# A change to a kernel

A Trainium2 kernel in raw Bass. Each change is traced through the code before it is run; then its result is given, and at the end why.

## The inputs

From the reference program:

~~~python
kernel_name = 'mk_conv_seq_d2_conv_nchw256_r2_6fe9de'
~~~

The reference program's inputs, by name, type and shape:

~~~text
x: float32 [8, 128, 32, 32]
L0_conv_norm_w: float32 [128]
L0_conv_norm_b: float32 [128]
L0_conv_wq: float32 [128, 128]
L0_conv_bq: float32 [128]
L0_conv_wk: float32 [128, 128]
L0_conv_bk: float32 [128]
L0_conv_wv: float32 [128, 128]
L0_conv_bv: float32 [128]
L0_conv_wp: float32 [128, 128]
L0_conv_bp: float32 [128]
L1_conv_w1: float32 [49, 32]
L1_conv_b1: float32 [32]
L1_conv_w2: float32 [32, 3]
L1_conv_b2: float32 [3]
L1_conv_wr: float32 [128, 128]
~~~

## The kernel

This version passes the check below. Parts that the changes do not touch are left out, as marked.

~~~python
from contextlib import ExitStack
import numpy as np
import concourse.bass as bass
from concourse import mybir
F32 = mybir.dt.float32
F32R = mybir.dt.float32r
ALU = mybir.AluOpType
ACT = mybir.ActivationFunctionType
AX = mybir.AxisListType
B, C, SIDE = 8, 128, 32
N = SIDE * SIDE
P = 128
HALF = 512
TILES = N // P
GROUPS = 16
GN_EPS = 1e-6
SCALE = float(C) ** -0.5
TAPS = 7
NK = TAPS * TAPS
KEPS = 1e-8
NZ = 7
CH = 16 * NZ
NF = (NK + 1) // 2
UA = 2 * CH + 2 * NF
UB = 4 * NZ
UR = UA + TILES * UB
UW = TILES * UA + UB
HID = 32
T_U1, T_U2, T_PR, T_EX, T_COS = 0, HALF, 2 * HALF, 2 * HALF + 2 * P, 2 * HALF + 2 * P + 2 * CH
T_END = T_COS + N
# ... lines 31 to 102 left out
M_EYE, M_AVG, M_MASK, M_SEL = 0, P, 2 * P, 2 * P + 16
M_XY = M_SEL + NF
M_ONES = M_XY + 2
M_MEAN = M_ONES + NK
M_TR = M_MEAN + 1
M_END = M_TR + NK
ML_P2, ML_P, ML_ABS, ML_BIG, ML_TINY, ML_RB = 0, 1, 3, 5, 6, 7
ML_S, ML_A, ML_SQ, ML_N2, ML_NR = 8, 10, 12, 14, 15
ML_M, ML_D, ML_GE, ML_SC, ML_SGN, ML_NN, ML_RN = 16, 17, 18, 20, 22, 23, 24
ML_UV, ML_LAM, ML_L2, ML_E, ML_K, ML_RS = 25, 27, 28, 29, 30, 31
GAM = 2 * NZ * CH
def attention_filter_kernel(nc, x, norm_w, norm_b, wq, bq, wk, bk, wv, bv, wp, bp, w1, b1, w2, b2,
# ... lines 115 to 117 left out
    with ExitStack() as ctx:
        def sb(name, shape, dt=F32):
            return ctx.enter_context(nc.sbuf_tensor(name, shape, dt))
        def sem(name):
            return ctx.enter_context(nc.semaphore(name))
        X = sb("X", [P, B * N])
        T = sb("T", [P, N])
        HNH, HNL = sb("HNH", [P, N], F32R), sb("HNL", [P, N], F32R)
        QH, QL = sb("QH", [P, N], F32R), sb("QL", [P, N], F32R)
        KH, KL = sb("KH", [P, N], F32R), sb("KL", [P, N], F32R)
        VH, VL = sb("VH", [P, TILES, P], F32R), sb("VL", [P, TILES, P], F32R)
        E = sb("E", [P, 4 * N])
        ETH = sb("ETH", [P, 2 * TILES * HALF], F32R)
        ETL = sb("ETL", [P, 2 * TILES * HALF], F32R)
        XTH, XTL = sb("XTH", [P, TILES, P], F32R), sb("XTL", [P, TILES, P], F32R)
        R = sb("R", [P, B * UR])
        ANH, ANL = sb("ANH", [P, UW], F32R), sb("ANL", [P, UW], F32R)
        SYN = sb("SYN", [P, T_END])
        MISC = sb("MISC", [P, M_END])
        WRAW = E[:, 0:5 * P].rearrange("p (i c) -> p i c", i=5)
        WT = E[:, 5 * P:9 * P].rearrange("p (i c) -> p i c", i=4)
        WPT = E[:, 9 * P:10 * P]
        WH, WL = sb("WH", [P, 4, P], F32R), sb("WL", [P, 4, P], F32R)
        VEC = sb("VEC", [P, 6])
        BQS, BVP = sb("BQS", [P, 1]), sb("BVP", [P, 1])
        STAT = sb("STAT", [P, B, 12])
        MV = sb("MV", [P, B, 2])
        GM, GD, GS = sb("GM", [P, B]), sb("GD", [P, B]), sb("GS", [P, B])
        GA, GB, GP = sb("GA", [P, B]), sb("GB", [P, B]), sb("GP", [P, 1])
        GP2, NR0 = sb("GP2", [P, 1]), sb("NR0", [P, 1])
        NMX, RS, RI = sb("NMX", [P, 2]), sb("RS", [P, 4]), sb("RI", [P, 4])
        W1, B1, W2 = sb("W1", [NK, HID]), sb("B1", [HID, 1]), sb("W2", [HID, 3])
        W2R, B2 = sb("W2R", [HID, 3, NK]), sb("B2", [NK, 3])
        C25, W1S, HIDV = sb("C25", [NF, B]), sb("W1S", [NF, HID]), sb("HIDV", [HID, B])
        ML = sb("ML", [NK, 33, B])
        MSQ, MS2 = T[:, 0:2 * B * NF], T[:, 2 * B * NF:3 * B * NF]
        MAB = T[:, 5 * P:5 * P + B * NF]
        K = sb("K", [NK, 2 * B])
        G3S = sb("G3S", [NK, P])
        PS = ctx.enter_context(nc.psum_tensor("PS", [P, 8 * HALF], F32))
        eye = MISC[:, M_EYE:M_EYE + P]
        avg = MISC[:, M_AVG:M_AVG + P]
        QI, KI, VI, RI_ = 0, 1, 2, 3
        def s_bank(t):
            return PS[:, (t % 2) * N:(t % 2 + 1) * N]
        def bank(i, n=HALF, parts=P):
            return PS[0:parts, i * HALF:i * HALF + n]
        ET_BANK, PV_BANK, MISC_BANK = 4, 6, 7
        at = [0]
        def carve(n):
            a = at[0]
            at[0] += n
            return ETH[:, a:a + n], ETL[:, a:a + n]
        SYH, SYL = carve(T_END)
        RTH, RTL = carve(4 * P)
        V3H, V3L = carve(P)
        VTH, VTL = carve(4 * P)
        GH, GL = carve(4 * CH)
        ZH, ZL = carve(N)
        KBH, KBL = carve(P)
        GAMS, GAM3S = E[0:NK, 0:GAM], E[0:NK, GAM:GAM + NK * NK]
        KHAT, KX, ZF, GF = E[:, 0:N], E[:, N:2 * N], E[:, 2 * N:3 * N], E[:, 3 * N:3 * N + 4 * CH]
        RST = T[:, 0:4 * P]
        R3S = T[0:NK, 4 * P:5 * P]
        GC = T[0:CH, 5 * P:5 * P + B * 4 * NZ]
        G3C = E[0:NK, 3 * N + 4 * CH:3 * N + 4 * CH + B * NK]
        names = """d_x0 d_xs d_w d_vec d_misc d_ana d_syn d_mlp d_gam d_out
            p_wt p_bvp p_w1s v_w1s a_root p_gn1 p_gn2 v_wt v_wpt v_wpv v_bvp v_bqs v_wl a_wh v_st v_gn g_gn a_ah g_al v_w2r
            v_t a_hh g_hl p_q a_qh v_ql p_k a_kh v_kl p_s v_mx a_exp v_ri g_scl p_tr a_hi v_lo
            p_pv v_x1 g_x1 p_xt a_xh v_xl p_v a_vh v_vl p_u a_ur
            v_m2 a_mag p_c25 v_c25 p_hid v_hid p_par v_ml v_n2 a_nr a_lam v_ex a_ex p_sum v_k p_kt p_g g_one v_g g_sl a_sh
            g_rst p_rt a_rth v_rtl p_r3 a_r3 v_g3s p_v3 a_v3h v_v3l v_gf a_gh v_gl p_vt a_vth v_vtl
            a_kbh v_kbl p_kh a_kh2 g_kx p_z v_z a_zh g_zl p_o v_o""".split()
        s = {n: sem(n) for n in names}
        block = ctx.enter_context(nc.Block())
        def passes(hi1, lo1, hi2, lo2):
            return ((hi1, hi2), (hi1, lo2), (lo1, hi2))
        def attention(run, eng):
            run(0, True, False, True)
            with eng.Fori(1, B - 1) as b:
                run(b, True, True, True)
            run(B - 1, True, True, False)
            run(B, False, True, False)
        def synthesis(first, step, eng):
            first()
            step(0, 3)
            with eng.Fori(1, B - 3) as i:
                step(i, 3)
            for i in range(B - 3, B):
                step(i, B - 1 - i)
        def is_later(n):
            return not isinstance(n, int) or n > 0
        @block.sync
        def _(sp):
            sp.dma_start(X[:, 0:N], x_v[0]).then_inc(s["d_x0"], 16)
            sp.dma_start(MISC[:], misc).then_inc(s["d_misc"], 16)
            for i, w in enumerate((wq, wk, wv, wp, wr)):
                sp.dma_start(WRAW[:, i, :], w).then_inc(s["d_w"], 16)
            for b in range(1, B):
                sp.dma_start(X[:, b * N:(b + 1) * N], x_v[b]).then_inc(s["d_xs"], 16)
            sp.dma_start(SYN[:], syn).then_inc(s["d_syn"], 16)
            sp.wait_ge(s["p_tr"], 2 * TILES * B)
            sp.dma_start(GAMS, gam).then_inc(s["d_gam"], 16)
            sp.dma_start(GAM3S, gam3).then_inc(s["d_gam"], 16)
            with sp.Fori(0, B) as b:
                sp.wait_ge(s["v_o"], 2 * b + 2)
                sp.dma_start(out_v[:, bass.ds(b, 1), :], X[:, bass.ds(b * N, N)])\
                    .then_inc(s["d_out"], 16)
            sp.wait_ge(s["d_out"], 16 * B)
        @block.tensor
        def _(pe):
            def mm(o, a, b_, start, stop):
                return pe.matmul(o, a, b_, start=start, stop=stop)
            pe.wait_ge(s["d_misc"], 16)
# ... lines 232 to 237 left out
            mm(bank(PV_BANK)[:, 0:P], WRAW[:, 2, :], WPT, True, True)
            mm(bank(PV_BANK)[:, P:P + 1], WPT, VEC[:, 4:5], True, True).then_inc(s["p_bvp"], 1)
            def group_norm(cols, n):
                lo, hi = cols
                pe.wait_ge(s["v_gn"], 6 * n + 1)
                mm(bank(PV_BANK)[:, 256:256 + hi - lo], avg, MV[:, lo:hi, 0], True, True)\
                    .then_inc(s["p_gn1"], 1)
                pe.wait_ge(s["v_gn"], 6 * n + 3)
                mm(bank(PV_BANK)[:, 288:288 + hi - lo], avg, GD[:, lo:hi], True, True)\
                    .then_inc(s["p_gn2"], 1)
            pe.wait_ge(s["v_bvp"], 1)
            group_norm((0, 1), 0)
            def project(w, bias_sem, base):
                for h in range(2):
                    o = PS[:, base + h * HALF:base + (h + 1) * HALF]
                    for n, (a, r) in enumerate(passes(WH[:, w, :], WL[:, w, :],
                                                      HNH[:, h * HALF:(h + 1) * HALF],
                                                      HNL[:, h * HALF:(h + 1) * HALF])):
                        ins = mm(o, a, r, n == 0, n == 2)
                    ins.then_inc(s[bias_sem], 1)
            def scores(b, t):
                q0 = slice(t * P, (t + 1) * P)
                for n, (a, r) in enumerate(passes(QH[:, q0], QL[:, q0], KH, KL)):
                    for h in range(2):
                        ins = mm(s_bank(t)[:, h * HALF:(h + 1) * HALF], a,
                                 r[:, h * HALF:(h + 1) * HALF], n == 0, n == 2)
                ins.then_inc(s["p_s"], 1)
            def transposes(b, t, after_first=True):
                pe.wait_ge(s["g_scl"], TILES * b + t + 1)
                for k in range(2):
                    if after_first:
                        pe.wait_ge(s["v_lo"], 2 * (TILES * b + t) + k - 1)
                    for j in range(4):
                        c0 = (t % 4) * N + (4 * k + j) * P
                        ins = pe.transpose(bank(ET_BANK + k)[:, j * P:(j + 1) * P],
                                           E[:, c0:c0 + P], eye)
                    ins.then_inc(s["p_tr"], 1)
            def values(b, h, c, first=False):
                if c == 0:
                    pe.wait_ge(s["v_lo"], 16 * b + 8 * h + 8)
                    if not first:
                        pe.wait_ge(s["v_x1"], 2 * b + h)
                if h == 0 and c == 0:
                    pe.wait_ge(s["v_vl"], 2 * b + 1)
                if h == 0 and c == 2:
                    pe.wait_ge(s["v_vl"], 2 * b + 2)
                for j in (2 * c, 2 * c + 1):
                    e0 = (h * TILES + j) * HALF
                    for n, (a, r) in enumerate(passes(VH[:, j, :], VL[:, j, :],
                                                      ETH[:, e0:e0 + HALF], ETL[:, e0:e0 + HALF])):
                        ins = mm(bank(PV_BANK), a, r, j == 0 and n == 0, j == TILES - 1 and n == 2)
                if c == 3:
                    ins.then_inc(s["p_pv"], 1)
            def x1_transposes(p, h):
                pe.wait_ge(s["v_x1"], 2 * p + h + 1)
                for j in range(4):
                    c0 = h * HALF + j * P
                    ins = pe.transpose(bank(MISC_BANK)[:, j * P:(j + 1) * P], T[:, c0:c0 + P], eye)
                ins.then_inc(s["p_xt"], 1)
            def project_v(b, h):
                for j in range(4):
                    t0 = (4 * h + j) * P
                    for n, (a, r) in enumerate(passes(HNH[:, t0:t0 + P], HNL[:, t0:t0 + P],
                                                      WH[:, VI, :], WL[:, VI, :])):
                        ins = mm(bank(MISC_BANK)[:, j * P:(j + 1) * P], a, r, n == 0, n == 2)
                ins.then_inc(s["p_v"], 1)
# ... lines 304 to 319 left out
            def image(b, cur, prev, nxt):
# ... lines 321 to 331 left out
                for t in range(TILES):
                    if cur:
# ... lines 334 to 341 left out
                        if t >= 2:
                            transposes(b, t - 2, after_first=prev or t > 2)
                    if prev:
                        if t == 0 and not cur:
                            transposes(p, 6)
                            values(p, 0, 2)
# ... lines 348 to 350 left out
                        if t == 2:
                            values(p, 1, 0)
                            if cur:
                                pe.wait_ge(s["a_ur"], b)
                            else:
# ... lines 356 to 358 left out
                            values(p, 1, 1)
                        if t == 4:
                            values(p, 1, 2)
                        if t == 5:
                            values(p, 1, 3)
                    if cur:
                        if t == 4:
                            if prev:
                                pe.wait_ge(s["v_xl"], 2 * p + 1)
                            project_v(b, 0)
                        if t == 5:
                            pe.wait_ge(s["v_vl"], 2 * b + 1)
                            project_v(b, 1)
                            if not prev:
                                group_norm((1, B), 1)
                    if t == 6:
                        if prev:
                            if cur:
                                pe.wait_ge(s["v_vl"], 2 * b + 2)
                            else:
                                pe.wait_ge(s["v_xl"], 2 * p + 1)
                            x1_transposes(p, 1)
                        if cur:
                            if not prev:
                                pe.wait_ge(s["v_gn"], 12)
                            values(b, 0, 0, first=not prev)
                    if t == 7:
                        if prev:
                            analysis(p)
                        if cur:
                            values(b, 0, 1)
            attention(image, pe)
            A, D = bank(6), bank(7)
            pe.wait_ge(s["v_x1"], 2 * B)
            pe.wait_ge(s["d_mlp"], 16 * 4)
            mm(A[0:NF, 128:128 + HID], MISC[0:NK, M_SEL:M_SEL + NF], W1[:], True, True)\
                .then_inc(s["p_w1s"], 1)
            pe.wait_ge(s["a_mag"], 1)
            for b in range(B):
                ins = mm(A[0:NF, b:b + 1], MAB[:, b * NF:(b + 1) * NF],
                         MISC[:, M_MEAN:M_MEAN + 1], True, True)
            ins.then_inc(s["p_c25"], 1)
            pe.wait_ge(s["v_c25"], 1)
            mm(D[0:HID, 0:B], W1S[:], C25[:], True, True).then_inc(s["p_hid"], 1)
            pe.wait_ge(s["v_hid"], 1)
            for j in range(3):
                ins = mm(A[0:NK, 32 + j * B:32 + (j + 1) * B], W2R[:, j, :], HIDV[:], True, True)
            ins.then_inc(s["p_par"], 1)
            def rt(n, again):
                pe.wait_ge(s["g_rst"], 2 * n + 2)
                if again:
                    pe.wait_ge(s["v_rtl"], n)
                for i in range(4):
                    ins = pe.transpose(bank(4)[0:CH, i * P:(i + 1) * P],
                                       RST[:, i * CH:(i + 1) * CH], eye)
                ins.then_inc(s["p_rt"], 1)
            def r3(n):
                pe.wait_ge(s["v_rtl"], n + 1)
                m = 0
                for c in range(2):
                    w = slice(T_PR + c * P, T_PR + (c + 1) * P)
                    d_ = slice((2 + c) * P, (3 + c) * P)
                    for a, r in passes(SYH[0:CH, w], SYL[0:CH, w], RTH[0:CH, d_], RTL[0:CH, d_]):
                        ins = mm(bank(5)[:, 0:P], a, r, m == 0, m == 5)
                        m += 1
                ins.then_inc(s["p_r3"], 1)
            def v3(n):
                pe.wait_ge(s["a_r3"], n + 1)
                pe.wait_ge(s["v_g3s"], n + 1)
                mm(bank(5)[:, P:2 * P], G3S[:], R3S, True, True).then_inc(s["p_v3"], 1)
            def vt(n):
                pe.wait_ge(s["v_v3l"], n + 1)
                pe.wait_ge(s["v_gl"], n + 1)
                for i in range(4):
# ... lines 433 to 435 left out
                    if i >= 2:
                        w = slice(T_EX + (i - 2) * CH, T_EX + (i - 1) * CH)
                        jobs += passes(SYH[0:NK, w], SYL[0:NK, w], V3H[0:NK, :], V3L[0:NK, :])
                    for m, (a, r) in enumerate(jobs):
                        ins = mm(bank(6)[0:CH, d_], a, r, m == 0, m == len(jobs) - 1)
                ins.then_inc(s["p_vt"], 1)
            def khat(n, h, again):
                if h == 0:
                    pe.wait_ge(s["v_kbl"], n + 1)
                if again:
                    pe.wait_ge(s["a_kh2"], 2 * n + h - 1)
                w = slice(T_COS + h * HALF, T_COS + (h + 1) * HALF)
                for m, (a, r) in enumerate(passes(KBH[0:NK, :], KBL[0:NK, :],
                                                  SYH[0:NK, w], SYL[0:NK, w])):
                    ins = mm(bank(2 + h), a, r, m == 0, m == 2)
                ins.then_inc(s["p_kh"], 1)
            def z(b, h):
                pe.wait_ge(s["v_vtl"], b + 1)
                jobs = []
                d_ = slice((2 + h) * P, (3 + h) * P)
                for a, r in passes(VTH[0:CH, d_], VTL[0:CH, d_], SYH[0:CH, T_U2:T_U2 + HALF],
                                   SYL[0:CH, T_U2:T_U2 + HALF]):
                    jobs.append((bank(h), a, r))
                w = slice(T_U1 + h * 256, T_U1 + (h + 1) * 256)
                grid = bank(h).rearrange("c (h w) -> c h w", w=SIDE)
                for i in range(2):
                    d_ = slice(i * P, (i + 1) * P)
                    for a, r in passes(VTH[0:CH, d_], VTL[0:CH, d_], SYH[0:CH, w], SYL[0:CH, w]):
                        jobs.append((grid[:, :, 16 * i:16 * (i + 1)], a,
                                     r.rearrange("c (h w) -> c h w", w=16)))
                for m, (o, a, r) in enumerate(jobs):
                    ins = mm(o, a, r, m == 0, m == len(jobs) - 1)
                ins.then_inc(s["p_z"], 1)
            def mix(b, h):
                pe.wait_ge(s["g_zl"], 2 * b + h + 1)
                if h == 1 or is_later(b):
                    pe.wait_ge(s["v_o"], 2 * b + h)
                d_ = slice(h * HALF, (h + 1) * HALF)
                for m, (a, r) in enumerate(passes(WH[:, RI_, :], WL[:, RI_, :], ZH[:, d_], ZL[:, d_])):
                    ins = mm(bank(7), a, r, m == 0, m == 2)
                ins.then_inc(s["p_o"], 1)
            def kernel_and_borders():
                pe.wait_ge(s["a_ex"], 1)
                mm(A[0:NK, 64:64 + B], MISC[0:NK, M_ONES:M_ONES + NK], ML[:, ML_K, :], True, True)\
                    .then_inc(s["p_sum"], 1)
                pe.wait_ge(s["v_k"], 1)
                pe.wait_ge(s["d_gam"], 32)
                mm(D[0:NK, 128:128 + B], MISC[0:NK, M_TR:M_TR + NK], K[:, 0:B], True, True)\
                    .then_inc(s["p_kt"], 1)
                for i in range(NK):
                    mm(bank(4)[0:NK, i * B:(i + 1) * B], GAM3S[:, i * NK:(i + 1) * NK],
                       K[:, 0:B], True, True)
                pe.wait_ge(s["v_k"], 2)
                pe.wait_ge(s["a_r3"], 1)
                for i in range(2 * NZ):
                    ins = mm(bank(5)[0:CH, i * 2 * B:(i + 1) * 2 * B],
                             GAMS[:, i * CH:(i + 1) * CH], K[:], True, True)
                ins.then_inc(s["p_g"], 1)
            def first():
                rt(0, False)
                r3(0)
                kernel_and_borders()
                khat(0, 0, False)
                pe.wait_ge(s["v_g"], 3)
                v3(0)
                khat(0, 1, False)
                vt(0)
                rt(1, True)
            def step(i, more):
                z(i, 0)
                z(i, 1)
                if more:
                    r3(i + 1)
                    khat(i + 1, 0, True)
                    v3(i + 1)
                    khat(i + 1, 1, True)
                mix(i, 0)
                if more:
                    vt(i + 1)
                mix(i, 1)
                if more > 1:
                    rt(i + 2, True)
            synthesis(first, step, pe)
        @block.scalar
        def _(act):
            for i, v in enumerate((norm_w, norm_b, bq, bk, bv, bp)):
                act.dma_start(VEC[:, i:i + 1], v.rearrange("(c a) -> c a", a=1))\
                    .then_inc(s["d_vec"], 16)
            act.dma_start(R[:, 0:UW], ana).then_inc(s["d_ana"], 16)
            act.dma_start(W1[:], w1).then_inc(s["d_mlp"], 16)
            act.dma_start(B1[:], b1.rearrange("(c a) -> c a", a=1)).then_inc(s["d_mlp"], 16)
            act.dma_start(W2[:], w2).then_inc(s["d_mlp"], 16)
            act.dma_start(B2[:], b2.rearrange("(a c) -> a c", a=1).broadcast_to([NK, 3]))\
                .then_inc(s["d_mlp"], 16)
            act.wait_ge(s["v_wpv"], 1)
            act.activation(WH[:], WT, ACT.Copy).then_inc(s["a_wh"], 1)
            def hn_hi(b):
                act.wait_ge(s["v_t"], b + 1)
                act.activation(HNH[:], T[:], ACT.Copy).then_inc(s["a_hh"], 1)
            hn_hi(0)
            act.wait_ge(s["d_ana"], 16)
            act.activation(ANH[:, 0:UA], R[:, 0:UA], ACT.Copy).then_inc(s["a_ur"], 1)
            act.activation(ANH[:, UA:UW], R[:, UA:UW], ACT.Copy).then_inc(s["a_ah"], 1)
            def project_hi(dst, base, bias, done, out_sem, b):
                for h in range(2):
                    act.wait_ge(s[done], 2 * b + h + 1)
                    act.activation(dst[:, h * HALF:(h + 1) * HALF],
                                   PS[:, base + h * HALF:base + (h + 1) * HALF], ACT.Identity,
                                   bias=bias).then_inc(s[out_sem], 1)
            def exp(b, t):
                act.wait_ge(s["v_mx"], TILES * b + t + 1)
                act.activation(E[:, (t % 4) * N:(t % 4 + 1) * N], s_bank(t), ACT.Exp,
                               bias=NMX[:, t % 2:t % 2 + 1],
                               accum_out=RS[:, t % 4:t % 4 + 1]).then_inc(s["a_exp"], 1)
            def et_hi(b, t):
                h, i = t // 4, t % 4
                et = ETH[:, :].rearrange("p (h j n) -> p h j n", h=2, j=TILES)
                for k in range(2):
                    act.wait_ge(s["p_tr"], 2 * (TILES * b + t) + k + 1)
                    act.activation(et[:, h, 4 * k:4 * k + 4, i * P:(i + 1) * P],
                                   bank(ET_BANK + k).rearrange("p (j n) -> p j n", j=4),
                                   ACT.Copy).then_inc(s["a_hi"], 1)
            def misc_hi(dst, done, n, out_sem):
                act.wait_ge(s[done], n)
                act.activation(dst, bank(MISC_BANK).rearrange("p (j n) -> p j n", j=4), ACT.Copy)\
                    .then_inc(s[out_sem], 1)
            def image(b, cur, prev, nxt):
                p = b - 1
                if not cur:
                    act.wait_ge(s["g_one"], 3)
                    act.activation(NR0[:], GP2[:], ACT.Sqrt).then_inc(s["a_root"], 1)
                if cur:
                    if not prev:
                        act.wait_ge(s["v_bqs"], 1)
                    project_hi(QH, 0, BQS[:, 0:1], "p_q", "a_qh", b)
                    project_hi(KH, N, VEC[:, 3:4], "p_k", "a_kh", b)
                for t in range(TILES):
                    if prev and t == 0:
                        et_hi(p, 6)
                    if cur and t >= 2:
                        et_hi(b, t - 2)
                    if prev and t == 1:
                        et_hi(p, 7)
                    if cur:
                        exp(b, t)
                    if nxt and t == TILES - 1:
                        hn_hi(b + 1)
                    if prev:
                        if t == 2:
                            misc_hi(XTH[:, 0:4, :], "p_xt", 2 * p + 1, "a_xh")
                    if cur:
                        if t == 4:
                            misc_hi(VH[:, 0:4, :], "p_v", 2 * b + 1, "a_vh")
                        if t == 5:
                            misc_hi(VH[:, 4:8, :], "p_v", 2 * b + 2, "a_vh")
                    if prev:
                        if t == 6:
                            misc_hi(XTH[:, 4:8, :], "p_xt", 2 * p + 2, "a_xh")
                        if t == 7:
                            act.wait_ge(s["p_u"], p + 1)
                            act.activation(R[:, bass.ds(p * UR, UR)], bank(MISC_BANK, UR), ACT.Copy)\
                                .then_inc(s["a_ur"], 1)
            attention(image, act)
            act.wait_ge(s["d_syn"], 16)
            act.wait_ge(s["v_x1"], 2 * B)
            act.activation(SYH, SYN[:], ACT.Copy).then_inc(s["a_sh"], 1)
            act.wait_ge(s["v_m2"], 2)
            act.activation(MAB, MS2, ACT.Sqrt).then_inc(s["a_mag"], 1)
            def k_hi(n):
                act.wait_ge(s["v_k"], 1)
                if is_later(n):
                    act.wait_ge(s["p_kh"], 2 * n)
                act.activation(KBH[0:NK, :], K[:, bass.ds(n, 1)].broadcast_to([NK, P]), ACT.Copy)\
                    .then_inc(s["a_kbh"], 1)
            def g_hi(n):
                act.wait_ge(s["v_gf"], n + 1)
                if is_later(n):
                    act.wait_ge(s["p_vt"], n)
                act.activation(GH[0:CH, :], GF[0:CH, :], ACT.Copy).then_inc(s["a_gh"], 1)
            def khat_copy(n, h):
                act.wait_ge(s["p_kh"], 2 * n + h + 1)
                if is_later(n):
                    act.wait_ge(s["g_kx"], 2 * n + h - 1)
                act.activation(KHAT[:, h * HALF:(h + 1) * HALF], bank(2 + h), ACT.Copy)\
                    .then_inc(s["a_kh2"], 1)
            def copy(dst, src, done, n, out_sem):
                act.wait_ge(s[done], n)
                act.activation(dst, src, ACT.Copy).then_inc(s[out_sem], 1)
            def z_hi(b, h):
                d_ = slice(h * HALF, (h + 1) * HALF)
                copy(ZH[:, d_], ZF[:, d_], "v_z", 2 * b + h + 1, "a_zh")
            def rt_hi(n):
                copy(RTH[0:CH, :], bank(4, HALF, CH), "p_rt", n + 1, "a_rth")
            def r3_copy(n):
                copy(R3S, bank(5, P, NK), "p_r3", n + 1, "a_r3")
            def v3_hi(n):
                copy(V3H[0:NK, :], PS[0:NK, 5 * HALF + P:5 * HALF + 2 * P], "p_v3", n + 1, "a_v3h")
            def vt_hi(n):
                copy(VTH[0:CH, :], bank(6, HALF, CH), "p_vt", n + 1, "a_vth")
            def roots():
                act.wait_ge(s["v_n2"], 1)
                act.activation(ML[:, ML_NR, :], ML[:, ML_N2, :], ACT.Sqrt).then_inc(s["a_nr"], 1)
                act.activation(ML[:, ML_LAM, :], ML[:, ML_P2, :], ACT.Exp).then_inc(s["a_lam"], 1)
            def first():
                rt_hi(0)
                roots()
                r3_copy(0)
                act.wait_ge(s["v_ex"], 1)
                act.activation(ML[:, ML_K, :], ML[:, ML_E, :], ACT.Exp, scale=-1.0)\
                    .then_inc(s["a_ex"], 1)
                k_hi(0)
                g_hi(0)
                khat_copy(0, 0)
                v3_hi(0)
                khat_copy(0, 1)
                k_hi(1)
                vt_hi(0)
            def step(i, more):
                if more:
                    rt_hi(i + 1)
                    g_hi(i + 1)
                z_hi(i, 0)
                z_hi(i, 1)
                if more:
                    r3_copy(i + 1)
                    khat_copy(i + 1, 0)
                    v3_hi(i + 1)
                    khat_copy(i + 1, 1)
                if more > 1:
                    k_hi(i + 2)
                if more:
                    vt_hi(i + 1)
            synthesis(first, step, act)
        @block.vector
        def _(dve):
            TT, TS, STT = dve.tensor_tensor, dve.tensor_scalar, dve.scalar_tensor_tensor
            def stats(b):
                for h in range(2):
                    dve.bn_stats(STAT[:, b, 6 * h:6 * h + 6],
                                 X[:, b * N + h * HALF:b * N + (h + 1) * HALF]).then_inc(s["v_st"], 1)
                dve.wait_ge(s["v_st"], 3 * b + 2)
                dve.bn_aggr(MV[:, b, :], STAT[:, b, :]).then_inc(s["v_st"], 1)
                dve.wait_ge(s["v_st"], 3 * b + 3)
            gn = [0]
            def gn_step(ins):
                gn[0] += 1
                ins.then_inc(s["v_gn"], 1)
                dve.wait_ge(s["v_gn"], gn[0])
            def group_norm_means(cols):
                lo, hi = cols
                gn_step(dve.tensor_copy(GM[:, lo:hi], MV[:, lo:hi, 0]))
            def group_norm(cols, n):
                lo, hi = cols
                w = hi - lo
                gm, gv = bank(PV_BANK)[:, 256:256 + w], bank(PV_BANK)[:, 288:288 + w]
                dve.wait_ge(s["p_gn1"], n + 1)
                gn_step(TT(GM[:, lo:hi], gm, MV[:, lo:hi, 0], ALU.subtract))
                TT(GS[:, lo:hi], GM[:, lo:hi], GM[:, lo:hi], ALU.mult).then_inc(s["v_st"], 1)
                dve.wait_ge(s["v_st"], 3 * B + 2 if n else 4)
                gn_step(TT(GD[:, lo:hi], GS[:, lo:hi], MV[:, lo:hi, 1], ALU.add))
                dve.wait_ge(s["p_gn2"], n + 1)
                gn_step(TS(GS[:, lo:hi], gv, GN_EPS, None, ALU.add))
                dve.wait_ge(s["g_gn"], n + 1)
                gn_step(TS(GA[:, lo:hi], GD[:, lo:hi], VEC[:, 0:1], None, ALU.mult))
                TT(GS[:, lo:hi], GM[:, lo:hi], MV[:, lo:hi, 0], ALU.add).then_inc(s["v_bqs"], 1)
                dve.wait_ge(s["v_bqs"], 2 + 2 * n)
                TT(GS[:, lo:hi], GS[:, lo:hi], GA[:, lo:hi], ALU.mult).then_inc(s["v_bqs"], 1)
                dve.wait_ge(s["v_bqs"], 3 + 2 * n)
                gn_step(TS(GB[:, lo:hi], GS[:, lo:hi], -1.0, VEC[:, 1:2], ALU.mult, ALU.add))
# ... lines 705 to 718 left out
            dve.wait_ge(s["p_bvp"], 1)
            dve.tensor_copy(WT[:, VI, :], bank(PV_BANK)[:, 0:P]).then_inc(s["v_wpv"], 1)
            dve.wait_ge(s["d_vec"], 16 * 6)
            TT(BVP[:], bank(PV_BANK)[:, P:P + 1], VEC[:, 5:6], ALU.add).then_inc(s["v_bvp"], 1)
            TS(BQS[:], VEC[:, 2:3], SCALE, None, ALU.mult).then_inc(s["v_bqs"], 1)
            group_norm((0, 1), 0)
            dve.wait_ge(s["a_wh"], 1)
            TT(WL[:], WT, WH[:].bitcast(F32), ALU.subtract).then_inc(s["v_wl"], 1)
            def hn(b):
                TS(T[:], X[:, bass.ds(b * N, N)], GA[:, bass.ds(b, 1)], GB[:, bass.ds(b, 1)],
                   ALU.mult, ALU.add).then_inc(s["v_t"], 1)
            hn(0)
            dve.wait_ge(s["v_bvp"], 1)
            def project_lo(dst, hi, base, bias, done, out_sem, b):
                for h in range(2):
                    d_ = slice(h * HALF, (h + 1) * HALF)
                    dve.wait_ge(s[done], 2 * b + h + 1)
                    STT(out=dst[:, d_], in0=PS[:, base + h * HALF:base + (h + 1) * HALF],
                        scalar=bias, in1=hi[:, d_].bitcast(F32), op0=ALU.add, op1=ALU.subtract)\
                        .then_inc(s[out_sem], 1)
            def row_max(b, t):
                dve.wait_ge(s["p_s"], TILES * b + t + 1)
                dve.tensor_reduce(NMX[:, t % 2:t % 2 + 1], s_bank(t), AX.X, ALU.max, negate=True)\
                    .then_inc(s["v_mx"], 1)
            def row_sum(b, t):
                dve.wait_ge(s["a_exp"], TILES * b + t + 1)
                dve.reciprocal(RI[:, t % 4:t % 4 + 1], RS[:, t % 4:t % 4 + 1])\
                    .then_inc(s["v_ri"], 1)
            def et_lo(b, t):
                h, i = t // 4, t % 4
                shape = dict(h=2, j=TILES)
                etl = ETL[:, :].rearrange("p (h j n) -> p h j n", **shape)
                eth = ETH[:, :].rearrange("p (h j n) -> p h j n", **shape)
                for k in range(2):
                    dve.wait_ge(s["a_hi"], 2 * (TILES * b + t) + k + 1)
                    part = (slice(None), h, slice(4 * k, 4 * k + 4), slice(i * P, (i + 1) * P))
                    TT(etl[part], bank(ET_BANK + k).rearrange("p (j n) -> p j n", j=4),
                       eth[part].bitcast(F32), ALU.subtract).then_inc(s["v_lo"], 1)
            def misc_lo(lo, hi, done, n, out_sem):
                dve.wait_ge(s[done], n)
                TT(lo, bank(MISC_BANK).rearrange("p (j n) -> p j n", j=4), hi.bitcast(F32),
                   ALU.subtract).then_inc(s[out_sem], 1)
            def residual(p, h):
                dve.wait_ge(s["p_pv"], 2 * p + h + 1)
                STT(out=T[:, h * HALF:(h + 1) * HALF], in0=bank(PV_BANK), scalar=BVP[:, 0:1],
                    in1=X[:, bass.ds(p * N + h * HALF, HALF)], op0=ALU.add, op1=ALU.add)\
                    .then_inc(s["v_x1"], 1)
            def image(b, cur, prev, nxt):
                p = b - 1
                if cur:
                    project_lo(QL, QH, 0, BQS[:, 0:1], "a_qh", "v_ql", b)
                    project_lo(KL, KH, N, VEC[:, 3:4], "a_kh", "v_kl", b)
                for t in range(TILES):
                    if prev and t == 0:
                        et_lo(p, 6)
                    if cur:
                        row_max(b, t)
                    if prev and t == 1:
                        et_lo(p, 7)
                    if cur and t >= 2:
                        et_lo(b, t - 2)
                    if cur:
                        if not prev and t in (1, 2, 3, 4):
                            if t == 1:
                                dve.wait_ge(s["d_xs"], 16 * (B - 1))
# ... lines 784 to 792 left out
                        row_sum(b, t)
                    if prev:
                        if t == 1:
                            residual(p, 0)
                        if t == 2:
                            misc_lo(XTL[:, 0:4, :], XTH[:, 0:4, :], "a_xh", 2 * p + 1, "v_xl")
                        if t == 5:
                            residual(p, 1)
                    if cur:
                        if t == 4:
                            misc_lo(VL[:, 0:4, :], VH[:, 0:4, :], "a_vh", 2 * b + 1, "v_vl")
                        if t == 5:
                            misc_lo(VL[:, 4:8, :], VH[:, 4:8, :], "a_vh", 2 * b + 2, "v_vl")
                            if not prev:
                                group_norm((1, B), 1)
                    if prev and t == 6:
                        misc_lo(XTL[:, 4:8, :], XTH[:, 4:8, :], "a_xh", 2 * p + 2, "v_xl")
            def stats_later(i):
                for h in range(2):
                    dve.bn_stats(STAT[:, i, 6 * h:6 * h + 6],
                                 X[:, i * N + h * HALF:i * N + (h + 1) * HALF])\
                        .then_inc(s["v_st"], 1)
                dve.wait_ge(s["v_st"], 3 * i + 3)
                dve.bn_aggr(MV[:, i, :], STAT[:, i, :]).then_inc(s["v_st"], 1)
                dve.wait_ge(s["v_st"], 3 * i + 4)
            attention(image, dve)
            A, D = bank(6), bank(7)
            dve.wait_ge(s["d_mlp"], 16 * 4)
            dve.tensor_copy(W2R[:], W2[:, :].rearrange("p (j a) -> p j a", a=1)
                            .broadcast_to([HID, 3, NK])).then_inc(s["v_w2r"], 1)
            dve.wait_ge(s["p_w1s"], 1)
            dve.tensor_copy(W1S[:], A[0:NF, 128:128 + HID]).then_inc(s["v_w1s"], 1)
            dve.wait_ge(s["a_ur"], B + 1)
            dve.wait_ge(s["g_x1"], 2 * B)
            fr = R[:, :].rearrange("p (b u) -> p b u", b=B)[:, :, 2 * CH:2 * CH + 2 * NF]
            sq = MSQ.rearrange("p (b u) -> p b u", b=B)
            TT(sq, fr, fr, ALU.mult).then_inc(s["v_m2"], 1)
            dve.wait_ge(s["v_m2"], 1)
            TT(MS2.rearrange("p (b u) -> p b u", b=B), sq[:, :, 0:NF], sq[:, :, NF:2 * NF], ALU.add)\
                .then_inc(s["v_m2"], 1)
            dve.wait_ge(s["p_c25"], 1)
            dve.tensor_copy(C25[:], A[0:NF, 0:B]).then_inc(s["v_c25"], 1)
            dve.wait_ge(s["p_hid"], 1)
            TS(HIDV[:], D[0:HID, 0:B], B1[:, 0:1], 0.0, ALU.add, ALU.max).then_inc(s["v_hid"], 1)
            ml = [0]
            def small(ins):
                ml[0] += 1
                ins.then_inc(s["v_ml"], 1)
            def settle():
                dve.wait_ge(s["v_ml"], ml[0])
            def m(i, n=1):
                return ML[:, i:i + n, :]
            def wide(i, n):
                return m(i).broadcast_to([NK, n, B])
            def params():
                dve.wait_ge(s["p_par"], 1)
                for j, row in enumerate((ML_P, ML_P + 1, ML_P2)):
                    small(TS(ML[:, row, :], A[0:NK, 32 + j * B:32 + (j + 1) * B], B2[:, j:j + 1],
                             None, ALU.add))
                settle()
            def mlp_kernel():
# ... lines 854 to 869 left out
                settle()
                TT(m(ML_N2), m(ML_SQ), m(ML_SQ + 1), ALU.add).then_inc(s["v_n2"], 1)
                small(TS(m(ML_GE), m(ML_S + 1), 0.0, None, ALU.is_lt))
                small(TS(m(ML_GE + 1), m(ML_S + 1), 0.0, None, ALU.is_ge))
# ... lines 874 to 909 left out
                settle()
                TT(m(ML_E), m(ML_UV), m(ML_UV + 1), ALU.add).then_inc(s["v_ex"], 1)
                dve.wait_ge(s["p_sum"], 1)
                small(TS(ML[:, ML_RS, :], A[0:NK, 64:64 + B], KEPS, None, ALU.add))
# ... lines 914 to 932 left out
            def lo(dst, full, hi, done, n, out_sem):
                dve.wait_ge(s[done], n)
                TT(dst, full, hi.bitcast(F32), ALU.subtract).then_inc(s[out_sem], 1)
            def g_full(n):
                if is_later(n):
                    dve.wait_ge(s["v_gl"], n)
                gc = GC[:, bass.ds(n * 4 * NZ, 4 * NZ)]
                TT(GF[0:CH, :].rearrange("p (c w q) -> p c w q", c=4, w=16),
                   gc.rearrange("p (c a q) -> p c a q", c=4, a=1).broadcast_to([CH, 4, 16, NZ]),
                   MISC[0:CH, M_MASK:M_MASK + 16].rearrange("p (c w q) -> p c w q", c=1, q=1)
                   .broadcast_to([CH, 4, 16, NZ]), ALU.mult).then_inc(s["v_gf"], 1)
            def g3_copy(n):
                if is_later(n):
                    dve.wait_ge(s["p_v3"], n)
                dve.tensor_copy(G3S[:, 0:NK], G3C[:, bass.ds(n * NK, NK)]).then_inc(s["v_g3s"], 1)
            def k_lo(n):
                lo(KBL[0:NK, :], K[:, bass.ds(n, 1)].broadcast_to([NK, P]), KBH[0:NK, :],
                   "a_kbh", n + 1, "v_kbl")
            def g_lo(n):
                dve.wait_ge(s["v_gf"], n + 1)
                lo(GL[0:CH, :], GF[0:CH, :], GH[0:CH, :], "a_gh", n + 1, "v_gl")
            def rt_lo(n):
                lo(RTL[0:CH, :], bank(4, HALF, CH), RTH[0:CH, :], "a_rth", n + 1, "v_rtl")
            def v3_lo(n):
                lo(V3L[0:NK, :], PS[0:NK, 5 * HALF + P:5 * HALF + 2 * P], V3H[0:NK, :],
                   "a_v3h", n + 1, "v_v3l")
            def vt_lo(n):
                lo(VTL[0:CH, :], bank(6, HALF, CH), VTH[0:CH, :], "a_vth", n + 1, "v_vtl")
            def z_sum(b, h):
                d_ = slice(h * HALF, (h + 1) * HALF)
                dve.wait_ge(s["p_z"], 2 * b + h + 1)
                dve.wait_ge(s["g_kx"], 2 * b + h + 1)
                if is_later(b):
                    dve.wait_ge(s["g_zl"], 2 * b + h - 1)
                TT(ZF[:, d_], bank(h), KX[:, d_], ALU.add).then_inc(s["v_z"], 1)
            def result(b, h):
                dve.wait_ge(s["p_o"], 2 * b + h + 1)
                xs = X[:, bass.ds(b * N + h * HALF, HALF)]
                TT(xs, bank(7), xs, ALU.add).then_inc(s["v_o"], 1)
            def first():
                params()
                rt_lo(0)
                mlp_kernel()
                k_lo(0)
                borders()
                g_full(0)
                g3_copy(0)
                g_lo(0)
                v3_lo(0)
                g_full(1)
                g3_copy(1)
                k_lo(1)
                vt_lo(0)
            def step(i, more):
                if more:
                    rt_lo(i + 1)
                z_sum(i, 0)
                z_sum(i, 1)
                if more:
                    g_lo(i + 1)
                    v3_lo(i + 1)
                if more > 1:
                    g_full(i + 2)
                result(i, 0)
                if more > 1:
                    g3_copy(i + 2)
                    k_lo(i + 2)
                if more:
                    vt_lo(i + 1)
                result(i, 1)
            synthesis(first, step, dve)
        @block.gpsimd
        def _(pool):
            TT = pool.tensor_tensor
            pool.memset(GP[:], -0.5).then_inc(s["g_one"], 1)
# ... lines 1008 to 1010 left out
            def rstd(cols, n):
                lo, hi = cols
                pool.wait_ge(s["v_gn"], 6 * n + 4)
                TT(GD[:, lo:hi], GS[:, lo:hi], GP[:, 0:1].broadcast_to([P, hi - lo]), ALU.pow)\
                    .then_inc(s["g_gn"], 1)
            def hn_lo(b):
                pool.wait_ge(s["a_hh"], b + 1)
                TT(HNL[:], T[:], HNH[:].bitcast(F32), ALU.subtract).then_inc(s["g_hl"], 1)
# ... lines 1019 to 1022 left out
            def scale(b, t):
                pool.wait_ge(s["v_ri"], TILES * b + t + 1)
                e = E[:, (t % 4) * N:(t % 4 + 1) * N]
                TT(e, e, RI[:, t % 4:t % 4 + 1].broadcast_to([P, N]), ALU.mult)\
                    .then_inc(s["g_scl"], 1)
            def keep_x1(p, h):
                pool.wait_ge(s["v_x1"], 2 * p + h + 1)
                pool.tensor_copy(X[:, bass.ds(p * N + h * HALF, HALF)],
                                 T[:, h * HALF:(h + 1) * HALF]).then_inc(s["g_x1"], 1)
            def image(b, cur, prev, nxt):
                p = b - 1
                for t in range(TILES):
# ... lines 1035 to 1044 left out
            attention(image, pool)
            pool.wait_ge(s["a_sh"], 1)
            TT(SYL, SYN[:], SYH.bitcast(F32), ALU.subtract).then_inc(s["g_sl"], 1)
            def rst(n):
                if is_later(n):
                    pool.wait_ge(s["p_rt"], n)
                else:
                    pool.wait_ge(s["a_mag"], 1)
                pool.tensor_copy(RST[:, 0:2 * CH], R[:, bass.ds(n * UR, 2 * CH)])\
                    .then_inc(s["g_rst"], 1)
                pool.tensor_copy(RST[:, 2 * CH:4 * CH], R[:, bass.ds(n * UR + UA, 2 * CH)])\
                    .then_inc(s["g_rst"], 1)
            def k_x1(n, h):
                d_ = slice(h * HALF, (h + 1) * HALF)
                pool.wait_ge(s["a_kh2"], 2 * n + h + 1)
                if is_later(n):
                    pool.wait_ge(s["v_z"], 2 * n + h - 1)
                TT(KX[:, d_], KHAT[:, d_], X[:, bass.ds(n * N + h * HALF, HALF)], ALU.mult)\
                    .then_inc(s["g_kx"], 1)
            def z_lo(b, h):
                d_ = slice(h * HALF, (h + 1) * HALF)
                pool.wait_ge(s["a_zh"], 2 * b + h + 1)
                TT(ZL[:, d_], ZF[:, d_], ZH[:, d_].bitcast(F32), ALU.subtract)\
                    .then_inc(s["g_zl"], 1)
            def first():
                rst(0)
                rst(1)
                k_x1(0, 0)
                k_x1(0, 1)
                rst(2)
            def step(i, more):
                z_lo(i, 0)
                z_lo(i, 1)
                if more:
                    k_x1(i + 1, 0)
                    k_x1(i + 1, 1)
                if more > 2:
                    rst(i + 3)
            synthesis(first, step, pool)
_ORDER = ["x", "L0_conv_norm_w", "L0_conv_norm_b", "L0_conv_wq", "L0_conv_bq", "L0_conv_wk",
          "L0_conv_bk", "L0_conv_wv", "L0_conv_bv", "L0_conv_wp", "L0_conv_bp", "L1_conv_w1",
          "L1_conv_b1", "L1_conv_w2", "L1_conv_b2", "L1_conv_wr"]
def kernel(**inputs):
# ... lines 1088 to 1093 left out
    for name, a in named:
        arrays[f"in_{name}"] = a
        args.append(nc.dram_tensor(f"in_{name}", a.shape, mybir.dt.from_np(a.dtype),
                                   kind="ExternalInput").ap())
    out = nc.dram_tensor("out_0", (B, C, SIDE, SIDE), F32, kind="ExternalOutput").ap()
# ... lines 1099 to 1102 left out
~~~

## The check

Each version is built for the chip and then run in the instruction-level simulator with its race detector on. The run must end, and the outputs must be finite and agree with the reference within bounds. A version can fail by a data race, a semaphore race, a deadlock, NaN or inf, wrong values, a read of memory that it has not written, or a refusal by the build. The simulator fills memory that was never written with NaN and refuses most reads of bytes that still belong to an earlier tile.

## Change 1, to the kernel above

~~~diff
--- before.py
+++ after.py
@@ -163,6 +163,7 @@
         def bank(i, n=HALF, parts=P):
             return PS[0:parts, i * HALF:i * HALF + n]
         ET_BANK, PV_BANK, MISC_BANK = 4, 6, 7
+        MIX_BANK = (7, 5)
         at = [0]
         def carve(n):
             a = at[0]
@@ -381,6 +382,11 @@
                         if cur:
                             if not prev:
                                 pe.wait_ge(s["v_gn"], 12)
+                                pe.wait_ge(s["d_mlp"], 16 * 4)
+                                mm(bank(PV_BANK)[0:NF, 320:320 + HID],
+                                   MISC[0:NK, M_SEL:M_SEL + NF], W1[:], True, True)\
+                                    .then_inc(s["p_w1s"], 1)
+                                pe.wait_ge(s["v_w1s"], 1)
                             values(b, 0, 0, first=not prev)
                     if t == 7:
                         if prev:
@@ -389,10 +395,6 @@
                             values(b, 0, 1)
             attention(image, pe)
             A, D = bank(6), bank(7)
-            pe.wait_ge(s["v_x1"], 2 * B)
-            pe.wait_ge(s["d_mlp"], 16 * 4)
-            mm(A[0:NF, 128:128 + HID], MISC[0:NK, M_SEL:M_SEL + NF], W1[:], True, True)\
-                .then_inc(s["p_w1s"], 1)
             pe.wait_ge(s["a_mag"], 1)
             for b in range(B):
                 ins = mm(A[0:NF, b:b + 1], MAB[:, b * NF:(b + 1) * NF],
@@ -412,8 +414,10 @@
                     ins = pe.transpose(bank(4)[0:CH, i * P:(i + 1) * P],
                                        RST[:, i * CH:(i + 1) * CH], eye)
                 ins.then_inc(s["p_rt"], 1)
-            def r3(n):
+            def r3(n, mixed=True):
                 pe.wait_ge(s["v_rtl"], n + 1)
+                if mixed:
+                    pe.wait_ge(s["v_o"], 2 * n - 2)
                 m = 0
                 for c in range(2):
                     w = slice(T_PR + c * P, T_PR + (c + 1) * P)
@@ -468,11 +472,11 @@
                 ins.then_inc(s["p_z"], 1)
             def mix(b, h):
                 pe.wait_ge(s["g_zl"], 2 * b + h + 1)
-                if h == 1 or is_later(b):
-                    pe.wait_ge(s["v_o"], 2 * b + h)
+                if is_later(b):
+                    pe.wait_ge(s["v_o"], 2 * b + h - 1)
                 d_ = slice(h * HALF, (h + 1) * HALF)
                 for m, (a, r) in enumerate(passes(WH[:, RI_, :], WL[:, RI_, :], ZH[:, d_], ZL[:, d_])):
-                    ins = mm(bank(7), a, r, m == 0, m == 2)
+                    ins = mm(bank(MIX_BANK[h]), a, r, m == 0, m == 2)
                 ins.then_inc(s["p_o"], 1)
             def kernel_and_borders():
                 pe.wait_ge(s["a_ex"], 1)
@@ -493,7 +497,7 @@
                 ins.then_inc(s["p_g"], 1)
             def first():
                 rt(0, False)
-                r3(0)
+                r3(0, False)
                 kernel_and_borders()
                 khat(0, 0, False)
                 pe.wait_ge(s["v_g"], 3)
@@ -503,11 +507,12 @@
                 rt(1, True)
             def step(i, more):
                 z(i, 0)
+                if more:
+                    r3(i + 1, is_later(i))
                 z(i, 1)
                 if more:
-                    r3(i + 1)
+                    v3(i + 1)
                     khat(i + 1, 0, True)
-                    v3(i + 1)
                     khat(i + 1, 1, True)
                 mix(i, 0)
                 if more:
@@ -591,14 +596,14 @@
                     if prev:
                         if t == 6:
                             misc_hi(XTH[:, 4:8, :], "p_xt", 2 * p + 2, "a_xh")
+                            if not cur:
+                                act.wait_ge(s["d_syn"], 16)
+                                act.activation(SYH, SYN[:], ACT.Copy).then_inc(s["a_sh"], 1)
                         if t == 7:
                             act.wait_ge(s["p_u"], p + 1)
                             act.activation(R[:, bass.ds(p * UR, UR)], bank(MISC_BANK, UR), ACT.Copy)\
                                 .then_inc(s["a_ur"], 1)
             attention(image, act)
-            act.wait_ge(s["d_syn"], 16)
-            act.wait_ge(s["v_x1"], 2 * B)
-            act.activation(SYH, SYN[:], ACT.Copy).then_inc(s["a_sh"], 1)
             act.wait_ge(s["v_m2"], 2)
             act.activation(MAB, MS2, ACT.Sqrt).then_inc(s["a_mag"], 1)
             def k_hi(n):
@@ -654,12 +659,14 @@
                 if more:
                     rt_hi(i + 1)
                     g_hi(i + 1)
+                if more:
+                    r3_copy(i + 1)
                 z_hi(i, 0)
+                if more:
+                    v3_hi(i + 1)
                 z_hi(i, 1)
                 if more:
-                    r3_copy(i + 1)
                     khat_copy(i + 1, 0)
-                    v3_hi(i + 1)
                     khat_copy(i + 1, 1)
                 if more > 1:
                     k_hi(i + 2)
@@ -805,6 +812,12 @@
                             misc_lo(VL[:, 4:8, :], VH[:, 4:8, :], "a_vh", 2 * b + 2, "v_vl")
                             if not prev:
                                 group_norm((1, B), 1)
+                                dve.wait_ge(s["d_mlp"], 16 * 4)
+                                dve.tensor_copy(W2R[:], W2[:, :].rearrange("p (j a) -> p j a", a=1)
+                                                .broadcast_to([HID, 3, NK])).then_inc(s["v_w2r"], 1)
+                                dve.wait_ge(s["p_w1s"], 1)
+                                dve.tensor_copy(W1S[:], bank(PV_BANK)[0:NF, 320:320 + HID])\
+                                    .then_inc(s["v_w1s"], 1)
                     if prev and t == 6:
                         misc_lo(XTL[:, 4:8, :], XTH[:, 4:8, :], "a_xh", 2 * p + 2, "v_xl")
             def stats_later(i):
@@ -817,11 +830,6 @@
                 dve.wait_ge(s["v_st"], 3 * i + 4)
             attention(image, dve)
             A, D = bank(6), bank(7)
-            dve.wait_ge(s["d_mlp"], 16 * 4)
-            dve.tensor_copy(W2R[:], W2[:, :].rearrange("p (j a) -> p j a", a=1)
-                            .broadcast_to([HID, 3, NK])).then_inc(s["v_w2r"], 1)
-            dve.wait_ge(s["p_w1s"], 1)
-            dve.tensor_copy(W1S[:], A[0:NF, 128:128 + HID]).then_inc(s["v_w1s"], 1)
             dve.wait_ge(s["a_ur"], B + 1)
             dve.wait_ge(s["g_x1"], 2 * B)
             fr = R[:, :].rearrange("p (b u) -> p b u", b=B)[:, :, 2 * CH:2 * CH + 2 * NF]
@@ -968,7 +976,7 @@
             def result(b, h):
                 dve.wait_ge(s["p_o"], 2 * b + h + 1)
                 xs = X[:, bass.ds(b * N + h * HALF, HALF)]
-                TT(xs, bank(7), xs, ALU.add).then_inc(s["v_o"], 1)
+                TT(xs, bank(MIX_BANK[h]), xs, ALU.add).then_inc(s["v_o"], 1)
             def first():
                 params()
                 rt_lo(0)
@@ -987,9 +995,10 @@
                 if more:
                     rt_lo(i + 1)
                 z_sum(i, 0)
+                if more:
+                    g_lo(i + 1)
                 z_sum(i, 1)
                 if more:
-                    g_lo(i + 1)
                     v3_lo(i + 1)
                 if more > 1:
                     g_full(i + 2)
~~~

### Trace

1. The hunks, in diff order.
 - `MIX_BANK = (7, 5)` is a new constant.
 - PE image 0, t 6: W1 selection matmul to bank 6 columns 320:352, with `d_mlp`, `p_w1s`, `v_w1s`.
 - PE tail: that matmul and its `v_x1`/`d_mlp` waits go.
 - `r3`: optional `v_o` wait of 2n-2.
 - `mix`: half 1 goes to bank 5, with a new `v_o` threshold.
 - `first`: `r3(0, False)`.
 - PE step: r3 between the z halves, v3 ahead of khat.
 - ACT image: SYH copy moves to the last image, t 6, and loses its `v_x1` wait.
 - ACT step: r3_copy and v3_hi move earlier.
 - DVE image: W2R and W1S copies move to image 0, t 5, and leave the tail.
 - `result` reads `MIX_BANK[h]`.
 - DVE step: g_lo moves between the z_sums.

2. W1 matmul, legality and bytes. Operands are `MISC[0:NK, M_SEL:M_SEL + NF]` and `W1[:]`, both F32 in SBUF with 49 partitions. Output is 25 partitions by 32 columns in one PSUM bank. MISC is covered by the `d_misc` wait at the head of PE. W1 is covered by `d_mlp` 64, the sum of all four DMAs on that semaphore. Group-norm columns are 256:263 and 288:295, so 320:352 is disjoint from them.

3. Does DVE still read bank 6 at that moment? PE has just waited `v_gn` 12. The `gv` read is the fourth gn step of round 1, count 10, so all those reads are over. DVE next touches the bank only after `p_w1s`, and PE then waits `v_w1s` 1 before `values(b, 0, 0, ...)`. Nothing overlaps in either direction.

4. Can DVE at t 5 and PE at t 6 block each other? DVE stops on `p_w1s`, before row_max(0,6). PE must reach its t 6 block without DVE's t 6 work. `transposes(0, 4)` needs `g_scl` 5, hence `v_ri` 5, and `v_lo` 7 then 8. et_lo(0,3) runs at DVE t 5 ahead of group_norm and brings `v_lo` to 8. The printed row_sum calls also precede the block. The score issue is in left-out lines. A tile 6 score, or even a tile 7 prefetch, would need the s_bank released by tile 4 or 5, whose row_max calls came at t 4 and t 5. The old code already made PE wait there for `v_gn` 12. No printed wait closes a cycle.

5. Removed waits in the PE tail. The old `v_x1` 16 guarded bank 6 against the last residual. The first tail write is now the c25 matmul, after `a_mag` 1. That comes from ACT after `v_m2` 2, which DVE raises after residual(7,1). Bank 7 for `p_hid` follows `v_c25`, and DVE had waited `a_ur` B+1 before that. DVE's later reads of B1 and B2 lie behind its own `d_mlp` 64 wait in image 0. W2R is written long before `v_hid` releases its PE reader. The order survives the removal.

6. SYH placement. SYH is ETH columns 0:2528 (T_END = 1504 + 1024), which is half 0, j 0 to 4. Could PE still read half 0 of image 7 there? The new copy follows `misc_hi(XTH[:, 4:8, :], "p_xt", 2 * p + 2, ...)` on ACT. PE raises that count in x1_transposes(7,1), after waiting `v_x1` 16. Residual(7,1) waits `p_pv` 16, so all values matmuls are complete, half 0 included. DVE's reads of ETH in et_lo end before `v_lo` 128, which values(7,1,0) demanded. The dropped `v_x1` wait is thus implied by `p_xt`.

7. SYL and progress around it. Pool writes ETL after `a_sh`, and the same chain covers ETL's readers and writers. `a_xh` is raised before the SYH copy, so misc_lo is not held up. `d_syn` belongs to a DMA issued with no prior wait. ACT then continues to `p_u`, and no printed line makes `p_u` depend on later ACT work. The analysis body is left out.

8. Bank 5, first trip (step 0). PE order: z(0,0), r3(1, False), z(0,1), v3(1), khat pair, mix(0,0), vt(1), mix(0,1). Is bank 5 free for r3(1) with no `v_o` wait? z(0,0) waited `v_vtl` 1, which lies behind vt(0), which waited `v_v3l` 1; DVE's v3_lo itself follows `a_v3h`. The border readers were covered by `v_g` 3. v3(1) waits `a_r3` 2, so the ACT read of columns 0:128 is over. mix(0,1) overwrites all 512 columns after vt(1) waited `v_v3l` 2, which ends both v3 readers. Free at each write.

9. Middle trip, i = 3. r3(4, True) waits `v_o` 6, so result(2,1) has finished with bank 5. v3(4), then vt(4) with `v_v3l` 5, precede mix(3,1), whose own wait is `v_o` 6. Bank 7: mix(3,0) waits `v_o` 5, meaning result(2,0) is done. Inside Fori, `is_later(i)` is true for a non-int.

10. Last trip, i = 7, more 0. No r3 or v3 runs. mix(7,0) waits `v_o` 13 and mix(7,1) waits 14, so result(6,1) has left bank 5. For b = 0 there is no `v_o` wait; bank 7's earlier reader, the kt read, belongs to the left-out mlp_kernel and sits before PE's old `v_k` 2 wait. DVE alone raises `v_o`, in order.

11. SBUF reuse after the reorder. R3S: r3_copy(i+1) waits `p_r3` i+2, and the Trainium skill's TensorE page says matmuls start and complete in program order, so v3(i) has read R3S. V3H and V3L are rewritten after `p_v3` i+2, behind vt(i). GL: g_lo(i+1) follows `a_gh` i+2, and g_hi waited `p_vt` i+1. ZH is rewritten after `p_z`, behind mix(i-1, both halves).

12. Queue order of the new step. ACT's r3_copy(i+1) needs r3(i+1), which needs rt_lo(i+1) (first on DVE) and `v_o` 2i from the previous DVE step. z_hi(i,0) needs z_sum(i,0), which precedes g_lo. g_lo needs g_hi, ahead of r3_copy on ACT. v3_hi needs v3(i+1): `a_r3` is already given, and `v_g3s` i+2 comes from the previous step or from first. z_hi(i,1) needs z_sum(i,1), behind a satisfied g_lo. khat_copy follows, then vt_hi. DVE's v3_lo precedes result(i,0); mix(i,0) needs `g_zl` 2i+1, reachable after z_hi(i,0). k_hi(i+2) waits `p_kh` 2i+4, issued before mix. The chain has no cycle for i = 0, 3 or 6.

13. Weighing. The riskiest new accesses are mix(i,1) into bank 5, closed by vt's `v_v3l` wait and the `v_o` waits, and the early SYH write, closed by `p_xt` 16. The remaining exposure is PE's unseen t 6 lines against the new DVE wait. The forecast is a pass.

Verdict before the run: it passes the check (chance of passing: 88 in 100).

### Result

The version passed the check.

## Why change 1 passed

A near version failed with a data race:

~~~text
PsumBankConflict: PSUM bank conflict (core 0): DVE READ(PS) and the earlier PE WRITE(PS) both use PSUM bank 6, partitions 0-31, and nothing orders them: the earlier instruction is PE instruction #115 and engine DVE is only synchronized with PE instructions through #114.
Prior Instruction I-238 :  PE Matmult wait:S[d_mlp]>=64 out=[dt.float32@PS_set+3392:[[4096, 25], [1, 32]]] in=[dt.float32@W1_set:[[32, 49], [1, 32]], dt.float32@MISC_set+272:[[398, 49], [1, 25]]] start_tensor_calc=True stop_tensor_calc=True tile_size=(64, 32) tile_position=(0, 0)  update:S[p_w1s]++1
[cut]
~~~

From that version to this one:

~~~diff
--- before.py
+++ after.py
@@ -373,8 +373,4 @@
                             if not prev:
                                 group_norm((1, B), 1)
-                                pe.wait_ge(s["d_mlp"], 16 * 4)
-                                mm(bank(PV_BANK)[0:NF, 320:320 + HID],
-                                   MISC[0:NK, M_SEL:M_SEL + NF], W1[:], True, True)\
-                                    .then_inc(s["p_w1s"], 1)
                     if t == 6:
                         if prev:
@@ -387,4 +383,8 @@
                             if not prev:
                                 pe.wait_ge(s["v_gn"], 12)
+                                pe.wait_ge(s["d_mlp"], 16 * 4)
+                                mm(bank(PV_BANK)[0:NF, 320:320 + HID],
+                                   MISC[0:NK, M_SEL:M_SEL + NF], W1[:], True, True)\
+                                    .then_inc(s["p_w1s"], 1)
                                 pe.wait_ge(s["v_w1s"], 1)
                             values(b, 0, 0, first=not prev)
~~~

The easiest place to break was the W1 selection matmul into bank 6, where the group-norm results also sit. Columns 320:352 are clear of 256:263 and 288:295, but the message states a conflict by bank and partitions (bank 6, partitions 0-31), and the PSUM page likewise orders engines by bank and quadrant. Separate columns therefore do not help.

The line that keeps it right is `pe.wait_ge(s["v_gn"], 12)` ahead of the matmul. In round 1 DVE's `gv` read is `TS(GS[:, lo:hi], gv, GN_EPS, None, ALU.add)`, raising `v_gn` to 10, so at 12 every group-norm read of the bank is finished.

The near version put the same matmul straight after `group_norm((1, B), 1)`, ahead of that wait. Its message names PE #115 with output offset 3392, which is 6*512 + 320, and says DVE was synchronized only through #114. The DVE read is not identified. It is likely the `gv` read, whose `p_gn2` wait covers the preceding matmul and nothing later.

After the matmul, the DVE copy waits for `p_w1s`, and PE waits for `v_w1s` 1 before `values(b, 0, 0, first=not prev)`. That orders the copy against both neighbours.

The trace in hindsight. The forecast was right. Step 3 decided it: it placed the `gv` read at count 10 and closed it with `v_gn` 12, the order the near version lost. Step 13 ranked the bank 5 and SYH accesses as riskiest, while the near version broke at the W1 matmul; the printed lines still close those two as steps 6, 8, 9 and 10 say. The pass settles, for the simulator, step 4's doubt about PE's unseen lines and the new DVE wait, and step 7's doubt about the left-out analysis body. Steps 8 and 10 also rested on left-out lines for `v_g` and the bank 7 kt read. Behaviour on a chip is not run.

To carry over. When a matmul is added to a PSUM bank that another engine still reads, check that a wait covering that engine's last read of the bank precedes it, even where the columns are disjoint.
